# A change to a kernel

A Trainium2 kernel in raw Bass. Each change is traced through the code before it is run; then its result is given, and at the end why.

## The inputs

From the reference program:

~~~python
kernel_name = 'mk_xattn_ffn_d1_seqx_r8_f024b9'
~~~

The reference program's inputs, by name, type and shape:

~~~text
x: float32 [8, 256, 256]
ctx_512: float32 [8, 64, 64]
L0_xattn_Wq: float32 [256, 256]
L0_xattn_Wkv_expand: float32 [512, 64]
L0_xattn_Wout: float32 [256, 256]
L0_ffn_w1: float32 [1024, 256]
L0_ffn_g1: float32 [256]
L0_ffn_w2: float32 [1024, 256]
L0_ffn_g2: float32 [256]
L0_ffn_w3: float32 [256, 1024]
L0_ffn_g3: float32 [1024]
~~~

## The kernel

This version passes the check below. Parts that the changes do not touch are left out, as marked.

~~~python
import concourse.bass as bass
from concourse import mybir
from contextlib import ExitStack
fp32 = mybir.dt.float32
bf16 = mybir.dt.bfloat16
i16 = mybir.dt.int16
ALU = mybir.AluOpType
ACT = mybir.ActivationFunctionType
AX = mybir.AxisListType
P = 128
ROUND = 1.5 * 2.0 ** 23
INT_BIAS = 0x4080
MASKED = -3.0e38
def need(engine, semaphore, value):
    if isinstance(value, int) and value <= 0:
        return
    engine.wait_ge(semaphore, value)
def build_program(nc, x_d, ctx_d, wq_d, wkv_d, wout_d, w1_d, g1_d, w2_d, g2_d, w3_d, g3_d, out_d):
    B, S, D = x_d.shape
    SK, L = ctx_d.shape[1:]
    H = w1_d.shape[0]
    NH = 16
    HD = D // NH
    TB = S // P
    DC = D // P
    HC = H // P
    HPC = NH // DC
    PR = HPC // 2
    BD = TB * D
    NT = B * TB
    WN = H * D // P
    BLK = WN // P
    stack = ExitStack()
    with stack:
        def sb(name, shape, dt=fp32):
            return stack.enter_context(nc.sbuf_tensor(name, shape, dt))
        def bank(name, columns=512):
            return stack.enter_context(nc.psum_tensor(name, [P, columns], fp32))
        def sem(name):
            return stack.enter_context(nc.semaphore(name))
        x_sb = sb("x_sb", [P, NT * D])
        wq_in = sb("wq_in", [P, DC, D])
        wout_in = sb("wout_in", [P, DC, D])
# ... lines 44 to 46 left out
        g12 = sb("g12", [P, 2, D])
# ... lines 48 to 55 left out
        woutT = sb("woutT", [P, DC, D])
# ... lines 57 to 91 left out
        bank4, bank5, bank6, bank7 = bank("bank4"), bank("bank5"), bank("bank6"), bank("bank7")
        halves = (bank6, bank7)
        down_banks = (bank4, bank7)
        x0_in, x_in, wq_ld, ctx_ld, wkv_ld, wout_ld, w_ld, g_ld = map(sem, (
            "x0_in", "x_in", "wq_ld", "ctx_ld", "wkv_ld", "wout_ld", "w_ld", "g_ld"))
        ones_set, const_set, ident_set, cast_set = map(sem, (
            "ones_set", "const_set", "ident_set", "cast_set"))
        wqT_done, ctxT_done, wkvT_done, kT_done, v_done, woutT_done = map(sem, (
            "wqT_done", "ctxT_done", "wkvT_done", "kT_done", "v_done", "woutT_done"))
        wqT_set, ctxT_set, wkvT_set, kT_set, v_set, woutT_set = map(sem, (
            "wqT_set", "ctxT_set", "wkvT_set", "kT_set", "v_set", "woutT_set"))
# ... lines 103 to 106 left out
        scores_done, max_ready, shifted, probs_ready, sums_ready, recip_ready = map(sem, (
            "scores_done", "max_ready", "shifted", "probs_ready", "sums_ready", "recip_ready"))
# ... lines 109 to 114 left out
        tanh_ready, tern_ready, wT_done, wT_ready = map(sem, (
            "tanh_ready", "tern_ready", "wT_done", "wT_ready"))
        def live(b):
            return not isinstance(b, int) or b < B
        xc = sb("xc", [P, TB, D])
        u = sb("u", [P, TB, 2, D])
        u_max = sb("u_max", [P, TB, 2])
        fb_bn = sb("fb_bn", [P, TB, 6])
        fb_mv = sb("fb_mv", [P, TB, 2])
# ... lines 124 to 129 left out
        qs_x = sb("qs_x", [P, TB, 2])
        dq_x = sb("dq_x", [P, B * TB * 2])
        d2_x = sb("d2_x", [P, B * TB * 2])
        round_c = sb("round_c", [P, 2])
        q_x = sb("q_x", [P, TB, 2, D])
# ... lines 135 to 139 left out
        c_h = sb("c_h", [P, 2, H])
# ... lines 141 to 146 left out
        qs_h = sb("qs_h", [P, 2])
        dq_h = sb("dq_h", [P, 2])
        q_h = sb("q_h", [P, 2, H])
        hT = sb("hT", [P, 2, HC, P], bf16)
        y = sb("y", [P, 2, D])
        b_bn, b_stats, xc_ready, u_ready, b_ve, b_a, u_max_ready = map(sem, (
            "b_bn", "b_stats", "xc_ready", "u_ready", "b_ve", "b_a", "u_max_ready"))
        um_scaled, mx_ready, rmx_ready, qsx_ready, dqx_ready, d2x_ready = map(sem, (
            "um_scaled", "mx_ready", "rmx_ready", "qsx_ready", "dqx_ready", "d2x_ready"))
        qx_ready, xT_done, xqT_ready = map(sem, ("qx_ready", "xT_done", "xqT_ready"))
        up1_done, up2_done, gate_ready, hh_ready, sq_ready, c_ready, cm_ready = map(sem, (
            "up1_done", "up2_done", "gate_ready", "hh_ready", "sq_ready", "c_ready", "cm_ready"))
        ms_ready, r_ready, ah_ready, mh_ready, rmh_ready, qsh_ready, dqh_ready = map(sem, (
            "ms_ready", "r_ready", "ah_ready", "mh_ready", "rmh_ready", "qsh_ready", "dqh_ready"))
        qh_ready, hT_done, hT_ready, down_done, y_ready = map(sem, (
            "qh_ready", "hT_done", "hT_ready", "down_done", "y_ready"))
        stored = (sem("stored_even"), sem("stored_odd"))
        def low_half(ap):
            return ap.bitcast(bf16).rearrange("p (n two) -> p n two", two=2)[:, :, 0]
        def schedule(engine, slot):
            for T in range(1, 2 * TB):
                slot(T, T % TB, T // TB)
            with engine.Fori(2, B - 2) as j:
                for t in range(TB):
                    slot(TB * j + t, t, j)
            for T in range(NT - 2 * TB, NT + 2):
                slot(T, T % TB, T // TB)
        def live_tile(T):
            return not isinstance(T, int) or 0 <= T < NT
        def tile_cols(b, t, n=D):
            return bass.ds(b * BD + t * D, n)
        with nc.Block() as block:
            @block.sync
            def _(sp):
                def load_x(b0, n):
                    return sp.dma_start(
                        x_sb[:, b0 * BD:(b0 + n) * BD].rearrange("p (n d) -> p n d", d=D),
                        x_d[b0:b0 + n].rearrange("b (t p) d -> p (b t) d", p=P))
# ... lines 185 to 196 left out
                def store(T, t):
                    need(sp, y_ready, T + 1)
                    sp.dma_start(out_d.rearrange("b s d -> (b s) d")[bass.ds(T * P, P), :],
                                 y[:, t, :]).then_inc(stored[t], 16)
# ... lines 201 to 206 left out
            def _(pool):
# ... lines 208 to 262 left out
                keys(0)
                pool.wait_ge(v_set, 1)
                values(0)
                norm(1)
                keys(1)
                norm(2)
                pool.wait_ge(v_set, 4)
                def iteration(j):
                    if live(j + 3):
                        norm(j + 3)
                    if live(j + 2):
                        keys(j + 2)
                    if live(j + 1):
                        values(j + 1)
                def factor(b):
                    need(pool, b_stats, b + 1)
                    g.tensor_tensor(out=fb_ve[:], in0=fb_mv[:, :, 1], in1=one_eps[:], op=ALU.mult).then_inc(b_ve, 1)
                    need(pool, b_ve, 2 * b + 1)
                    g.tensor_tensor(out=fb_ve[:], in0=fb_ve[:], in1=eps_eps[:], op=ALU.add).then_inc(b_ve, 1)
                    need(pool, b_ve, 2 * b + 2)
                    g.tensor_tensor(out=fb_a[:], in0=fb_ve[:], in1=neg_half[:], op=ALU.pow).then_inc(b_a, 1)
                def scaled(b):
                    need(pool, xc_ready, b + 1)
                    need(pool, qx_ready, 2 * b)
                    for t in range(TB):
                        last = g.tensor_tensor(out=u[:, t, :, :],
                                               in0=xc[:, t, :].unsqueeze(1).to_broadcast([P, 2, D]),
                                               in1=g12[:], op=ALU.mult)
                    last.then_inc(u_ready, 1)
                def root(T, t):
                    need(pool, ms_ready, T + 1)
                    g.tensor_tensor(out=r_h[:, t:t + 1], in0=ms_h[:, t:t + 1], in1=neg_half[:, 0:1],
                                    op=ALU.pow).then_inc(r_ready, 1)
                    need(pool, r_ready, T + 1)
                    g.tensor_tensor(out=a_h[:, t:t + 1], in0=r_h[:, t:t + 1], in1=dq_x[:, bass.ds(2 * T + 1, 1)],
                                    op=ALU.mult).then_inc(ah_ready, 1)
                def gained(T, t):
                    need(pool, hh_ready, T + 1)
                    g.tensor_tensor(out=c_h[:, t, :], in0=hh[:, t, :], in1=g3b[:], op=ALU.mult).then_inc(c_ready, 1)
                def slot(T, t, b):
                    if live_tile(T):
                        gained(T, t)
                        root(T, t)
                    if t == 1 and live(b + 2):
                        factor(b + 2)
                        scaled(b + 2)
                iteration(0)
                with pool.Fori(1, 4) as j:
                    iteration(j)
                iteration(4)
                iteration(5)
                pool.wait_ge(g_ld, 48)
                factor(0)
                scaled(0)
                iteration(6)
                factor(1)
                scaled(1)
                slot(0, 0, 0)
                schedule(pool, slot)
            @block.tensor
            def _(pe):
                def transpose(out, in_, n=P):
                    return nc.tensor.matmul(out, in_, ident[0:n, 0:n], is_transpose=True, start=True, stop=True)
                pe.wait_ge(ident_set, 1)
                def square_T(bank_, w):
                    for kc in range(DC):
                        for oc in range(DC):
                            last = transpose(bank_[:, (kc * DC + oc) * P:(kc * DC + oc + 1) * P],
                                             w[:, oc, kc * P:(kc + 1) * P])
                    return last
                def values_of(b):
                    for n in range(2):
                        last = nc.tensor.matmul((bank4 if b % 4 == 0 else bank7)[:, n * D:(n + 1) * D], ctxT[:, b + n, :, :],
                                                wkvT[:, D:2 * D], start=True, stop=True)
                    last.then_inc(v_done, 1)
                def normT(b):
                    need(pe, n_ready, b + 1)
                    for kc in range(DC):
                        for t in range(TB):
                            last = transpose(bank6[:, kc * S + t * P:kc * S + (t + 1) * P],
                                             nrm[:, t, kc * P:(kc + 1) * P])
                    last.then_inc(nT_done, 1)
# ... lines 345 to 352 left out
                def scores(b):
                    need(pe, shifted, 2 * b)
                    for c in range(DC):
                        nc.tensor.matmul(wide[:, c * 512:(c + 1) * 512], ident_h[:], mask_h[:],
                                         start=True, stop=False)
                    need(pe, qT_ready, b + 1)
                    need(pe, kp_ready, b + 1)
                    for t in range(TB):
                        for c in range(DC):
                            n = t * DC + c
                            last = nc.tensor.matmul(wide[:, n * 512:(n + 1) * 512], qT[:, c, t * P:(t + 1) * P],
                                                    k_diag[:, c, :, :], start=(t == 1), stop=True)
                        last.then_inc(scores_done, 1)
                def probs_T(b, t):
                    need(pe, probs_ready, 2 * b + t + 1)
                    if t == 0 and live(b + 2):
                        need(pe, nT_ready, b + 3)
                    for g in range(2):
                        if t == 1:
                            need(pe, pT_ready, 4 * b + g + 1)
                        for i in range(PR):
                            n = g * PR + i
                            last = transpose(halves[g][:, i * P:(i + 1) * P], probs[:, t, n * P:(n + 1) * P])
                        last.then_inc(pT_done, 1)
                def weigh(b):
                    need(pe, pT_ready, 4 * b + 4)
                    need(pe, vp_ready, b + 1)
                    need(pe, bank4_free, b + 1)
                    for c in range(DC):
                        for r in range(PR):
                            last = nc.tensor.matmul(bank4[32 * r:32 * r + 32, c * S:(c + 1) * S],
                                                    v_pair[:, c * PR + r, :, :], probsT[:, c * PR + r, :],
                                                    start=True, stop=True)
                    last.then_inc(pv_done, 1)
                def recip_T(b):
                    need(pe, recip_wide, b + 1)
                    if live(b + 2):
                        need(pe, qT_ready, b + 3)
                    for c in range(DC):
                        for t in range(TB):
                            last = transpose(bank5[:, c * S + t * P:c * S + (t + 1) * P], recip_w[:, t, c * P:(c + 1) * P])
                    last.then_inc(rT_done, 1)
                def project(b):
                    need(pe, attnT_ready, b + 1)
                    for t in range(TB):
                        for c in range(DC):
                            last = nc.tensor.matmul(bank4[:, t * D:(t + 1) * D], attnT[:, c, t * P:(t + 1) * P],
                                                    woutT[:, c, :], start=(c == 0), stop=(c == DC - 1))
                    last.then_inc(wo_done, 1)
                def weights_T(i):
                    need(pe, tern_ready, i + 1)
                    for n in range(BLK):
                        last = nc.tensor.matmul(wide[:].bitcast(bf16)[:, n * P:(n + 1) * P],
                                                w_tern[:, n * P:(n + 1) * P], ident_h[:],
                                                is_transpose=True, start=True, stop=True)
                    last.then_inc(wT_done, 1)
# ... lines 409 to 435 left out
                pe.wait_ge(v_set, 2)
                values_of(4)
                values_of(6)
                pe.wait_ge(wout_ld, 16)
                square_T(bank6, wout_in).then_inc(woutT_done, 1)
                pe.wait_ge(woutT_set, 1)
                normT(2)
                def iteration(j, i=None):
                    first = isinstance(j, int) and j == 0
                    if live(j + 1):
                        scores(j + 1)
                    if first:
                        pe.wait_ge(v_set, 4)
                    probs_T(j, 0)
                    if not first:
                        project(j - 1)
                    probs_T(j, 1)
                    if live(j + 2):
                        query(j + 2)
                    weigh(j)
                    if i is not None:
                        need(pe, shifted, 2 * j + 4)
                        weights_T(i)
                    recip_T(j)
                    if live(j + 3):
                        normT(j + 3)
                    if i is not None:
                        need(pe, wT_ready, i + 1)
# ... lines 464 to 471 left out
                def transposed(bank_, q, n):
                    return nc.tensor.matmul(bank_[:].bitcast(bf16)[:, n * P:(n + 1) * P], low_half(q), ident_h[:],
                                            is_transpose=True, start=True, stop=True)
                def tokens_T(b):
                    need(pe, xqT_ready, b)
                    for t in range(TB):
                        need(pe, qx_ready, 2 * b + t + 1)
                        for w in range(2):
                            for c in range(DC):
                                last = transposed(bank6, q_x[:, t, w, c * P:(c + 1) * P], (t * 2 + w) * DC + c)
                    last.then_inc(xT_done, 1)
                def up(T, t, b):
                    for w, done in ((0, up1_done), (1, up2_done)):
                        if w == 0:
                            need(pe, xqT_ready, b + 1)
                            need(pe, gate_ready, T)
                        else:
                            need(pe, hh_ready, T)
                        w_cols = wT[:, w * WN:(w + 1) * WN].rearrange("p (n c k) -> p n c k", c=DC, k=P)
                        for n in range(H // 512):
                            for c in range(DC):
                                last = nc.tensor.matmul(wide[:, (w * 2 + n) * 512:(w * 2 + n + 1) * 512],
                                                        xqT[:, t, w, c, :], w_cols[:, 4 * n:4 * n + 4, c, :],
                                                        start=(c == 0), stop=(c == DC - 1))
                        last.then_inc(done, 1)
                def hidden_T(T, t):
                    need(pe, qh_ready, T + 1)
                    for n in range(HC):
                        last = transposed(bank5, q_h[:, t, n * P:(n + 1) * P], n)
                    last.then_inc(hT_done, 1)
                def down(T, t):
                    need(pe, hT_ready, T + 1)
                    need(pe, y_ready, T - 1)
                    w_cols = wT[:, 2 * WN:3 * WN].rearrange("p (o n k) -> p n o k", o=DC, k=P)
                    for n in range(HC):
                        last = nc.tensor.matmul(down_banks[t][:, 0:D], hT[:, t, n, :], w_cols[:, n, :, :],
                                                start=(n == 0), stop=(n == HC - 1))
                    last.then_inc(down_done, 1)
                def slot(T, t, b):
                    if live_tile(T + 1):
                        up(T + 1, 1 - t, b + t)
                    if live_tile(T - 1):
                        hidden_T(T - 1, 1 - t)
                    if t == 0 and live(b + 1):
                        tokens_T(b + 1)
                    if live_tile(T - 1):
                        down(T - 1, 1 - t)
                iteration(6)
                tokens_T(0)
                need(pe, xqT_ready, 1)
                probs_T(7, 0)
                project(6)
                probs_T(7, 1)
                need(pe, shifted, 2 * B)
                up(0, 0, 0)
                weigh(7)
                recip_T(7)
                slot(0, 0, 0)
                project(7)
                need(pe, bank4_free, B + 1)
                schedule(pe, slot)
            @block.scalar
            def _(act):
                a = nc.scalar
                def normalise(b):
                    need(act, nb_done, 2 * b + 2)
                    need(act, nT_done, b)
                    for t in range(TB):
                        last = a.activation(nrm[:, t, :], x_sb[:, tile_cols(b, t)], ACT.Identity,
                                            scale=ln_rstd[:, t:t + 1], bias=ln_nb[:, t:t + 1])
                    last.then_inc(n_ready, 1)
                def norm_T_copy(b):
                    need(act, nT_done, b + 1)
                    a.copy(nT[:].rearrange("p c s -> p (c s)"), bank6[:]).then_inc(nT_ready, 1)
                def query_copy(b):
                    need(act, q_done, b + 1)
                    need(act, scores_done, 2 * b)
                    a.copy(qT[:].rearrange("p c s -> p (c s)"), bank5[:]).then_inc(qT_ready, 1)
                def probs_T_copy(b, t):
                    for g in range(2):
                        need(act, pT_done, 4 * b + 2 * t + g + 1)
                        a.copy(probsT[:, g * PR:(g + 1) * PR, t * P:(t + 1) * P],
                               halves[g][:].rearrange("p (n s) -> p n s", s=P)).then_inc(pT_ready, 1)
                def recip_widen(b):
                    need(act, recip_ready, b + 1)
                    a.copy(recip_w[:].rearrange("p t (n d) -> p (t n) d", d=HD),
                           recip[:].rearrange("p t n -> p (t n)").unsqueeze(2).to_broadcast(
                               [P, TB * NH, HD])).then_inc(recip_wide, 1)
                def recip_T_copy(b):
                    need(act, rT_done, b + 1)
                    a.copy(recipT[:].rearrange("p c s -> p (c s)"), bank5[:]).then_inc(rT_ready, 1)
                def exponentials(b, t):
                    need(act, shifted, 2 * b + t + 1)
                    a.activation(probs[:, t, :], probs[:, t, :], ACT.Exp).then_inc(probs_ready, 1)
                def abs_sums(i):
                    a.activation(wT[:, bass.ds(i * WN, WN)], w_in[:, bass.ds(i * WN, WN)], ACT.Abs,
                                 accum_out=abs_sum[:, bass.ds(i, 1)]).then_inc(abs_done, 1)
                def weight_tanh(i):
                    a.activation(w_tanh[:], w_in[:, bass.ds(i * WN, WN)], ACT.Tanh,
                                 scale=w_inv[:, bass.ds(i, 1)]).then_inc(tanh_ready, 1)
                act.dma_start(wq_in[:], wq_d.rearrange("(n p) l -> p n l", p=P)).then_inc(wq_ld, 16)
                normalise(0)
                norm_T_copy(0)
                query_copy(0)
                act.wait_ge(kT_done, 1)
                a.copy(kT[:, 1, :], wide[:, 1536:2048]).then_inc(kT_set, 1)
                act.wait_ge(x_in, 16)
                normalise(1)
                norm_T_copy(1)
                query_copy(1)
                for n, bank_ in ((4, bank4), (6, bank7)):
                    act.wait_ge(v_done, n // 2 + 1)
                    a.copy(v_all[:, n:n + 2, :].rearrange("p b d -> p (b d)"), bank_[:]).then_inc(v_set, 1)
                exponentials(0, 0)
                act.wait_ge(woutT_done, 1)
                a.copy(woutT[:].rearrange("p c s -> p (c s)"), bank6[:]).then_inc(woutT_set, 1)
                exponentials(0, 1)
                normalise(2)
                def iteration(j, meanwhile=None):
                    if not isinstance(j, int) or j:
                        recip_T_copy(j - 1)
                    if live(j + 2):
                        norm_T_copy(j + 2)
                    if meanwhile is not None:
                        meanwhile()
                    recip_widen(j)
                    probs_T_copy(j, 0)
                    probs_T_copy(j, 1)
                    if live(j + 3):
                        normalise(j + 3)
                    if live(j + 2):
                        query_copy(j + 2)
                    if live(j + 1):
                        exponentials(j + 1, 0)
                        exponentials(j + 1, 1)
                def all_abs_sums():
                    act.wait_ge(w_ld, 48)
                    for i in range(3):
                        abs_sums(i)
                iteration(0, all_abs_sums)
                act.wait_ge(inv_ready, 1)
                with act.Fori(1, 4) as j:
                    iteration(j, lambda: weight_tanh(j - 1))
                iteration(4)
                act.wait_ge(ln_in, 1)
                a.activation(w_ln[:], w_ln[:], ACT.Ln).then_inc(ln_out, 1)
                iteration(5)
                act.wait_ge(const_set, 3)
                def quantise(b):
                    need(act, u_ready, b + 1)
                    need(act, qsx_ready, b + 1)
                    need(act, xT_done, b)
                    for t in range(TB):
                        for w in range(2):
                            last = a.activation(q_x[:, t, w, :], u[:, t, w, :], ACT.Identity,
                                                scale=qs_x[:, t, w:w + 1], bias=round_c[:, 0:1])
                        last.then_inc(qx_ready, 1)
                def tokens_T_copy(b):
                    need(act, xT_done, b + 1)
                    need(act, up2_done, 2 * b)
                    a.activation(xqT[:].rearrange("p t w c k -> p (t w c k)"), bank6[:].bitcast(i16), ACT.Identity,
                                 bias=round_c[:, 1:2]).then_inc(xqT_ready, 1)
                def silu(T, t, b):
                    need(act, up1_done, T + 1)
                    need(act, dqx_ready, b + 1)
                    a.activation(gate[:, t, :], wide[:, 0:H], ACT.Silu,
                                 scale=dq_x[:, bass.ds(2 * T, 1)]).then_inc(gate_ready, 1)
                def square(T, t):
                    need(act, hh_ready, T + 1)
                    a.activation(sq_junk[:], hh[:, t, :], ACT.Square,
                                 accum_out=sum_sq[:, t:t + 1]).then_inc(sq_ready, 1)
                def hidden_T_copy(T, t):
                    need(act, hT_done, T + 1)
                    a.activation(hT[:, t, :, :].rearrange("p n k -> p (n k)"), bank5[:].bitcast(i16), ACT.Identity,
                                 bias=round_c[:, 1:2]).then_inc(hT_ready, 1)
                def slot(T, t, b):
                    if t == 1 and live(b + 1):
                        tokens_T_copy(b + 1)
                    if live_tile(T):
                        square(T, t)
                    if live_tile(T + 1):
                        silu(T + 1, 1 - t, b + t)
                    if t == 0 and live(b + 1):
                        quantise(b + 1)
                    if live_tile(T - 1):
                        hidden_T_copy(T - 1, 1 - t)
                iteration(6, lambda: quantise(0))
                tokens_T_copy(0)
                iteration(7)
                silu(0, 0, 0)
                recip_T_copy(7)
                slot(0, 0, 0)
                schedule(act, slot)
            @block.vector
            def _(dve):
                v = nc.vector
                def measure(b):
                    need(dve, stats_done, b)
                    need(dve, nb_done, 2 * b)
                    for t in range(TB):
                        v.bn_stats(ln_bn[:, t, :], x_sb[:, tile_cols(b, t)]).then_inc(bn_done, 1)
                    need(dve, bn_done, 2 * b + 2)
                def aggregate(b):
                    for t in range(TB):
                        last = v.bn_aggr(ln_mv[:, t, :], ln_bn[:, t, :])
                    last.then_inc(stats_done, 1)
                def by_head(ap, t):
                    return ap[:].rearrange("p (t n k) -> p t n k", t=TB, k=SK)[:, t, :, :]
# ... lines 680 to 689 left out
                def sums(b, between=None):
                    for t in range(TB):
                        if t == 1 and between is not None:
                            between()
                        need(dve, probs_ready, 2 * b + t + 1)
                        v.tensor_reduce(out=row_sum[:, t, :], in_=probs[:, t, :].rearrange("p (n k) -> p n k", k=SK),
                                        op=ALU.add, axis=AX.X).then_inc(sums_ready, 1)
                    need(dve, sums_ready, 2 * b + 2)
                    v.reciprocal(recip[:], row_sum[:]).then_inc(recip_ready, 1)
                def divide(b):
                    need(dve, pv_done, b + 1)
                    need(dve, rT_ready, b + 1)
                    v.tensor_tensor(attnT[:].rearrange("p c s -> p (c s)"), bank4[:],
                                    recipT[:].rearrange("p c s -> p (c s)"), ALU.mult).then_inc(attnT_ready, 1)
                def residual(b):
                    need(dve, wo_done, b + 1)
                    cols = bass.ds(b * BD, BD)
                    v.tensor_tensor(x_sb[:, cols], bank4[:], x_sb[:, cols], ALU.add).then_inc(bank4_free, 1)
                def ternary(i):
                    need(dve, tanh_ready, i + 1)
                    v.tensor_scalar(w_tern[:], w_tanh[:], ROUND, ROUND, ALU.add, ALU.subtract).then_inc(tern_ready, 1)
                def weights_T_copy(i):
                    need(dve, wT_done, i + 1)
                    v.tensor_copy(wT[:, bass.ds(i * WN, WN)], wide[:].bitcast(bf16)[:, 0:WN]).then_inc(wT_ready, 1)
# ... lines 714 to 745 left out
                def iteration(j, i=None, meanwhile=None):
                    first = isinstance(j, int) and j == 0
                    if not first:
                        divide(j - 1)
                    sums(j)
                    if i is not None:
                        ternary(i)
                    if meanwhile is not None:
                        meanwhile()
                    if live(j + 3):
                        measure(j + 3)
                    if live(j + 1):
                        maximum(j + 1, 0)
                    if live(j + 3):
                        aggregate(j + 3)
                    if live(j + 1):
                        maximum(j + 1, 1)
                    if not first:
                        residual(j - 1)
                    if live(j + 1):
                        shift(j + 1, 0)
                        shift(j + 1, 1)
                    if i is not None:
                        weights_T_copy(i)
# ... lines 770 to 772 left out
                def step(instruction):
                    steps[0] += 1
                    instruction.then_inc(ws_step, 1)
                    dve.wait_ge(ws_step, steps[0])
# ... lines 777 to 791 left out
                v.scalar_tensor_tensor(out=w_ln[:], in0=w_s[:], scalar=1.0, in1=one_minus, op0=ALU.add,
                                       op1=ALU.mult).then_inc(ln_in, 1)
                def measure_sum(b):
                    need(dve, b_stats, b)
                    for t in range(TB):
                        v.bn_stats(fb_bn[:, t, :], x_sb[:, tile_cols(b, t)]).then_inc(b_bn, 1)
                    need(dve, b_bn, 2 * b + 2)
                def centre(b):
                    for t in range(TB):
                        last = v.bn_aggr(fb_mv[:, t, :], fb_bn[:, t, :])
                    last.then_inc(b_stats, 1)
                    need(dve, b_stats, b + 1)
                    for t in range(TB):
                        last = v.tensor_scalar(xc[:, t, :], x_sb[:, tile_cols(b, t)], fb_mv[:, t, 0:1], None,
                                               ALU.subtract)
                    last.then_inc(xc_ready, 1)
                def token_max(b):
                    need(dve, u_ready, b + 1)
                    v.tensor_reduce(out=u_max[:], in_=u[:], op=ALU.max, axis=AX.X,
                                    apply_absolute_value=True).then_inc(u_max_ready, 1)
                def scales_1(b):
                    need(dve, b_a, b + 1)
                    need(dve, u_max_ready, b + 1)
                    v.tensor_tensor(m_x[:], u_max[:], fb_a[:].unsqueeze(2).to_broadcast([P, TB, 2]),
                                    ALU.mult).then_inc(um_scaled, 1)
                def scales_2(b):
                    need(dve, um_scaled, b + 1)
                    v.tensor_scalar(m_x[:], m_x[:], 1e-4, None, ALU.max).then_inc(mx_ready, 1)
                def scales_3(b):
                    need(dve, mx_ready, b + 1)
                    v.reciprocal(rm_x[:], m_x[:]).then_inc(rmx_ready, 1)
                    v.tensor_tensor(dq_x[:, bass.ds(b * 2 * TB, 2 * TB)].rearrange("p (t w) -> p t w", w=2), m_x[:],
                                    w_ath[:, 0:2].unsqueeze(1).to_broadcast([P, TB, 2]),
                                    ALU.mult).then_inc(dqx_ready, 1)
                def scales_4(b):
                    cols = bass.ds(b * 2 * TB, 2 * TB)
                    need(dve, rmx_ready, b + 1)
                    v.scalar_tensor_tensor(out=qs_x[:], in0=rm_x[:], scalar=127.0,
                                           in1=fb_a[:].unsqueeze(2).to_broadcast([P, TB, 2]), op0=ALU.mult,
                                           op1=ALU.mult).then_inc(qsx_ready, 1)
                    need(dve, dqx_ready, b + 1)
                    v.scalar_tensor_tensor(out=d2_x[:, cols], in0=dq_x[:, cols], scalar=1.0 / H, in1=dq_x[:, cols],
                                           op0=ALU.mult, op1=ALU.mult).then_inc(d2x_ready, 1)
                def gated(T, t):
                    need(dve, gate_ready, T + 1)
                    need(dve, up2_done, T + 1)
                    v.tensor_tensor(hh[:, t, :], gate[:, t, :], wide[:, H:2 * H], ALU.mult).then_inc(hh_ready, 1)
                def mean_square(T, t):
                    need(dve, sq_ready, T + 1)
                    v.tensor_scalar(ms_h[:, t:t + 1], sum_sq[:, t:t + 1], d2_x[:, bass.ds(2 * T + 1, 1)], 1e-8,
                                    ALU.mult, ALU.add).then_inc(ms_ready, 1)
                def hidden_max(T, t):
                    need(dve, c_ready, T + 1)
                    v.tensor_reduce(out=c_max[:, t:t + 1], in_=c_h[:, t, :], op=ALU.max, axis=AX.X,
                                    apply_absolute_value=True).then_inc(cm_ready, 1)
# ... lines 847 to 851 left out
                def hidden_recip(T, t):
                    one = slice(t, t + 1)
                    need(dve, mh_ready, T + 1)
                    v.reciprocal(rm_h[:, one], m_h[:, one]).then_inc(rmh_ready, 1)
                    v.tensor_scalar(dq_h[:, one], m_h[:, one], w_ath[:, 2:3], None, ALU.mult).then_inc(dqh_ready, 1)
                def hidden_scale(T, t):
                    one = slice(t, t + 1)
                    need(dve, rmh_ready, T + 1)
                    v.tensor_scalar(qs_h[:, one], rm_h[:, one], a_h[:, one], 127.0, ALU.mult, ALU.mult).then_inc(qsh_ready, 1)
                def quantise(T, t):
                    need(dve, qsh_ready, T + 1)
                    need(dve, hT_done, T - 1)
                    v.tensor_scalar(q_h[:, t, :], c_h[:, t, :], qs_h[:, t:t + 1], ROUND + INT_BIAS, ALU.mult,
                                    ALU.add).then_inc(qh_ready, 1)
                def finish(T, t, b):
                    need(dve, down_done, T + 1)
                    need(dve, dqh_ready, T + 1)
                    need(dve, stored[t], 16 * b)
                    v.scalar_tensor_tensor(out=y[:, t, :], in0=down_banks[t][:, 0:D], scalar=dq_h[:, t:t + 1],
                                           in1=x_sb[:, bass.ds(T * D, D)], op0=ALU.mult,
                                           op1=ALU.add).then_inc(y_ready, 1)
                def slot(T, t, b):
                    front = t == 0 and live(b + 1)
                    if live_tile(T):
                        gated(T, t)
                    if live_tile(T - 1):
                        hidden_clip(T - 1, 1 - t)
                    if front:
                        token_max(b + 1)
                    if t == 1 and live(b + 2):
                        measure_sum(b + 2)
                    if live_tile(T - 1):
                        hidden_recip(T - 1, 1 - t)
                    if live_tile(T - 2):
                        finish(T - 2, t, b - 1)
                    if front:
                        scales_1(b + 1)
                    if t == 1 and live(b + 2):
                        centre(b + 2)
                    if live_tile(T - 1):
                        hidden_scale(T - 1, 1 - t)
                        if front:
                            scales_2(b + 1)
                        quantise(T - 1, 1 - t)
                    elif front:
                        scales_2(b + 1)
                    if front:
                        scales_3(b + 1)
                    if live_tile(T):
                        mean_square(T, t)
                    if front:
                        scales_4(b + 1)
                    if live_tile(T):
                        hidden_max(T, t)
                def front_end(b):
                    token_max(b)
                    scales_1(b)
                    scales_2(b)
                    scales_3(b)
                    scales_4(b)
                def log_branch():
                    dve.wait_ge(ln_out, 1)
                    step(v.tensor_scalar(log, w_ln[:], 0.5, None, ALU.mult))
                    step(v.tensor_tensor(diff, poly, log, ALU.subtract))
                    step(v.tensor_tensor(diff, diff, small, ALU.mult))
                    step(v.tensor_tensor(w_ath[:], log, diff, ALU.add))
                    v.tensor_scalar(w_ath[:], w_ath[:], 1.0 / 127, None, ALU.mult).then_inc(ath_ready, 1)
                iteration(5, meanwhile=log_branch)
                measure_sum(0)
                centre(0)
                dve.wait_ge(ath_ready, 1)
                iteration(6, meanwhile=lambda: front_end(0))
                measure_sum(1)
                centre(1)
                divide(6)
                sums(7)
                residual(6)
                slot(0, 0, 0)
                divide(7)
                residual(7)
                schedule(dve, slot)
_INS = ["x", "ctx_512", "L0_xattn_Wq", "L0_xattn_Wkv_expand", "L0_xattn_Wout", "L0_ffn_w1", "L0_ffn_g1",
        "L0_ffn_w2", "L0_ffn_g2", "L0_ffn_w3", "L0_ffn_g3"]
def kernel(**inputs):
# ... lines 936 to 940 left out
    for name in _INS:
        a = np.ascontiguousarray(inputs[name])
        arrays[f"in_{name}"] = a
        args.append(nc.dram_tensor(f"in_{name}", a.shape, mybir.dt.from_np(a.dtype), kind="ExternalInput").ap())
    out = nc.dram_tensor("out", inputs["x"].shape, fp32, kind="ExternalOutput").ap()
# ... lines 946 to 949 left out
~~~

## The check

Each version is built for the chip and then run in the instruction-level simulator with its race detector on. The run must end, and the outputs must be finite and agree with the reference within bounds. A version can fail by a data race, a semaphore race, a deadlock, NaN or inf, wrong values, a read of memory that it has not written, or a refusal by the build. The simulator fills memory that was never written with NaN and refuses most reads of bytes that still belong to an earlier tile.

## Change 1, to the kernel above

~~~diff
--- before.py
+++ after.py
@@ -116,7 +116,6 @@
             "tanh_ready", "tern_ready", "wT_done", "wT_ready"))
         def live(b):
             return not isinstance(b, int) or b < B
-        xc = sb("xc", [P, TB, D])
         u = sb("u", [P, TB, 2, D])
         u_max = sb("u_max", [P, TB, 2])
         fb_bn = sb("fb_bn", [P, TB, 6])
@@ -149,8 +148,8 @@
         q_h = sb("q_h", [P, 2, H])
         hT = sb("hT", [P, 2, HC, P], bf16)
         y = sb("y", [P, 2, D])
-        b_bn, b_stats, xc_ready, u_ready, b_ve, b_a, u_max_ready = map(sem, (
-            "b_bn", "b_stats", "xc_ready", "u_ready", "b_ve", "b_a", "u_max_ready"))
+        b_bn, b_stats, u_ready, b_ve, b_a, u_max_ready = map(sem, (
+            "b_bn", "b_stats", "u_ready", "b_ve", "b_a", "u_max_ready"))
         um_scaled, mx_ready, rmx_ready, qsx_ready, dqx_ready, d2x_ready = map(sem, (
             "um_scaled", "mx_ready", "rmx_ready", "qsx_ready", "dqx_ready", "d2x_ready"))
         qx_ready, xT_done, xqT_ready = map(sem, ("qx_ready", "xT_done", "xqT_ready"))
@@ -281,14 +280,6 @@
                     g.tensor_tensor(out=fb_ve[:], in0=fb_ve[:], in1=eps_eps[:], op=ALU.add).then_inc(b_ve, 1)
                     need(pool, b_ve, 2 * b + 2)
                     g.tensor_tensor(out=fb_a[:], in0=fb_ve[:], in1=neg_half[:], op=ALU.pow).then_inc(b_a, 1)
-                def scaled(b):
-                    need(pool, xc_ready, b + 1)
-                    need(pool, qx_ready, 2 * b)
-                    for t in range(TB):
-                        last = g.tensor_tensor(out=u[:, t, :, :],
-                                               in0=xc[:, t, :].unsqueeze(1).to_broadcast([P, 2, D]),
-                                               in1=g12[:], op=ALU.mult)
-                    last.then_inc(u_ready, 1)
                 def root(T, t):
                     need(pool, ms_ready, T + 1)
                     g.tensor_tensor(out=r_h[:, t:t + 1], in0=ms_h[:, t:t + 1], in1=neg_half[:, 0:1],
@@ -305,7 +296,6 @@
                         root(T, t)
                     if t == 1 and live(b + 2):
                         factor(b + 2)
-                        scaled(b + 2)
                 iteration(0)
                 with pool.Fori(1, 4) as j:
                     iteration(j)
@@ -313,10 +303,8 @@
                 iteration(5)
                 pool.wait_ge(g_ld, 48)
                 factor(0)
-                scaled(0)
                 iteration(6)
                 factor(1)
-                scaled(1)
                 slot(0, 0, 0)
                 schedule(pool, slot)
             @block.tensor
@@ -436,15 +424,12 @@
                 pe.wait_ge(v_set, 2)
                 values_of(4)
                 values_of(6)
-                pe.wait_ge(wout_ld, 16)
-                square_T(bank6, wout_in).then_inc(woutT_done, 1)
-                pe.wait_ge(woutT_set, 1)
-                normT(2)
                 def iteration(j, i=None):
                     first = isinstance(j, int) and j == 0
                     if live(j + 1):
                         scores(j + 1)
                     if first:
+                        normT(2)
                         pe.wait_ge(v_set, 4)
                     probs_T(j, 0)
                     if not first:
@@ -457,6 +442,10 @@
                         need(pe, shifted, 2 * j + 4)
                         weights_T(i)
                     recip_T(j)
+                    if first:
+                        pe.wait_ge(wout_ld, 16)
+                        square_T(bank6, wout_in).then_inc(woutT_done, 1)
+                        pe.wait_ge(woutT_set, 1)
                     if live(j + 3):
                         normT(j + 3)
                     if i is not None:
@@ -496,6 +485,7 @@
                         last.then_inc(done, 1)
                 def hidden_T(T, t):
                     need(pe, qh_ready, T + 1)
+                    need(pe, hT_ready, T)
                     for n in range(HC):
                         last = transposed(bank5, q_h[:, t, n * P:(n + 1) * P], n)
                     last.then_inc(hT_done, 1)
@@ -508,14 +498,14 @@
                                                 start=(n == 0), stop=(n == HC - 1))
                     last.then_inc(down_done, 1)
                 def slot(T, t, b):
+                    if t == 1 and live(b + 1):
+                        tokens_T(b + 1)
+                    if live_tile(T - 2):
+                        down(T - 2, t)
                     if live_tile(T + 1):
                         up(T + 1, 1 - t, b + t)
                     if live_tile(T - 1):
                         hidden_T(T - 1, 1 - t)
-                    if t == 0 and live(b + 1):
-                        tokens_T(b + 1)
-                    if live_tile(T - 1):
-                        down(T - 1, 1 - t)
                 iteration(6)
                 tokens_T(0)
                 need(pe, xqT_ready, 1)
@@ -583,8 +573,6 @@
                     act.wait_ge(v_done, n // 2 + 1)
                     a.copy(v_all[:, n:n + 2, :].rearrange("p b d -> p (b d)"), bank_[:]).then_inc(v_set, 1)
                 exponentials(0, 0)
-                act.wait_ge(woutT_done, 1)
-                a.copy(woutT[:].rearrange("p c s -> p (c s)"), bank6[:]).then_inc(woutT_set, 1)
                 exponentials(0, 1)
                 normalise(2)
                 def iteration(j, meanwhile=None):
@@ -604,11 +592,14 @@
                     if live(j + 1):
                         exponentials(j + 1, 0)
                         exponentials(j + 1, 1)
-                def all_abs_sums():
+                def first_abs_sums():
                     act.wait_ge(w_ld, 48)
-                    for i in range(3):
-                        abs_sums(i)
-                iteration(0, all_abs_sums)
+                    abs_sums(0)
+                iteration(0, first_abs_sums)
+                abs_sums(1)
+                abs_sums(2)
+                act.wait_ge(woutT_done, 1)
+                a.copy(woutT[:].rearrange("p c s -> p (c s)"), bank6[:]).then_inc(woutT_set, 1)
                 act.wait_ge(inv_ready, 1)
                 with act.Fori(1, 4) as j:
                     iteration(j, lambda: weight_tanh(j - 1))
@@ -617,15 +608,11 @@
                 a.activation(w_ln[:], w_ln[:], ACT.Ln).then_inc(ln_out, 1)
                 iteration(5)
                 act.wait_ge(const_set, 3)
-                def quantise(b):
-                    need(act, u_ready, b + 1)
-                    need(act, qsx_ready, b + 1)
-                    need(act, xT_done, b)
-                    for t in range(TB):
-                        for w in range(2):
-                            last = a.activation(q_x[:, t, w, :], u[:, t, w, :], ACT.Identity,
-                                                scale=qs_x[:, t, w:w + 1], bias=round_c[:, 0:1])
-                        last.then_inc(qx_ready, 1)
+                def quantise(T, t):
+                    need(act, qsh_ready, T + 1)
+                    need(act, hT_done, T - 1)
+                    a.activation(q_h[:, t, :], c_h[:, t, :], ACT.Identity, scale=qs_h[:, t:t + 1],
+                                 bias=round_c[:, 0:1]).then_inc(qh_ready, 1)
                 def tokens_T_copy(b):
                     need(act, xT_done, b + 1)
                     need(act, up2_done, 2 * b)
@@ -645,17 +632,17 @@
                     a.activation(hT[:, t, :, :].rearrange("p n k -> p (n k)"), bank5[:].bitcast(i16), ACT.Identity,
                                  bias=round_c[:, 1:2]).then_inc(hT_ready, 1)
                 def slot(T, t, b):
+                    if live_tile(T - 2):
+                        hidden_T_copy(T - 2, t)
                     if t == 1 and live(b + 1):
                         tokens_T_copy(b + 1)
                     if live_tile(T):
                         square(T, t)
                     if live_tile(T + 1):
                         silu(T + 1, 1 - t, b + t)
-                    if t == 0 and live(b + 1):
-                        quantise(b + 1)
                     if live_tile(T - 1):
-                        hidden_T_copy(T - 1, 1 - t)
-                iteration(6, lambda: quantise(0))
+                        quantise(T - 1, 1 - t)
+                iteration(6)
                 tokens_T_copy(0)
                 iteration(7)
                 silu(0, 0, 0)
@@ -792,19 +779,20 @@
                 v.scalar_tensor_tensor(out=w_ln[:], in0=w_s[:], scalar=1.0, in1=one_minus, op0=ALU.add,
                                        op1=ALU.mult).then_inc(ln_in, 1)
                 def measure_sum(b):
-                    need(dve, b_stats, b)
                     for t in range(TB):
                         v.bn_stats(fb_bn[:, t, :], x_sb[:, tile_cols(b, t)]).then_inc(b_bn, 1)
                     need(dve, b_bn, 2 * b + 2)
-                def centre(b):
+                def aggregate_sum(b):
                     for t in range(TB):
                         last = v.bn_aggr(fb_mv[:, t, :], fb_bn[:, t, :])
                     last.then_inc(b_stats, 1)
+                def centre(b):
                     need(dve, b_stats, b + 1)
                     for t in range(TB):
-                        last = v.tensor_scalar(xc[:, t, :], x_sb[:, tile_cols(b, t)], fb_mv[:, t, 0:1], None,
-                                               ALU.subtract)
-                    last.then_inc(xc_ready, 1)
+                        last = v.scalar_tensor_tensor(
+                            out=u[:, t, :, :], in0=x_sb[:, tile_cols(b, t)].unsqueeze(1).to_broadcast([P, 2, D]),
+                            scalar=fb_mv[:, t, 0:1], in1=g12[:], op0=ALU.subtract, op1=ALU.mult)
+                    last.then_inc(u_ready, 1)
                 def token_max(b):
                     need(dve, u_ready, b + 1)
                     v.tensor_reduce(out=u_max[:], in_=u[:], op=ALU.max, axis=AX.X,
@@ -832,6 +820,14 @@
                     need(dve, dqx_ready, b + 1)
                     v.scalar_tensor_tensor(out=d2_x[:, cols], in0=dq_x[:, cols], scalar=1.0 / H, in1=dq_x[:, cols],
                                            op0=ALU.mult, op1=ALU.mult).then_inc(d2x_ready, 1)
+                def quantise(b):
+                    need(dve, qsx_ready, b + 1)
+                    need(dve, xT_done, b)
+                    for t in range(TB):
+                        for w in range(2):
+                            last = v.tensor_scalar(q_x[:, t, w, :], u[:, t, w, :], qs_x[:, t, w:w + 1],
+                                                   ROUND + INT_BIAS, ALU.mult, ALU.add)
+                        last.then_inc(qx_ready, 1)
                 def gated(T, t):
                     need(dve, gate_ready, T + 1)
                     need(dve, up2_done, T + 1)
@@ -858,11 +854,6 @@
                     one = slice(t, t + 1)
                     need(dve, rmh_ready, T + 1)
                     v.tensor_scalar(qs_h[:, one], rm_h[:, one], a_h[:, one], 127.0, ALU.mult, ALU.mult).then_inc(qsh_ready, 1)
-                def quantise(T, t):
-                    need(dve, qsh_ready, T + 1)
-                    need(dve, hT_done, T - 1)
-                    v.tensor_scalar(q_h[:, t, :], c_h[:, t, :], qs_h[:, t:t + 1], ROUND + INT_BIAS, ALU.mult,
-                                    ALU.add).then_inc(qh_ready, 1)
                 def finish(T, t, b):
                     need(dve, down_done, T + 1)
                     need(dve, dqh_ready, T + 1)
@@ -880,27 +871,26 @@
                         token_max(b + 1)
                     if t == 1 and live(b + 2):
                         measure_sum(b + 2)
+                        aggregate_sum(b + 2)
                     if live_tile(T - 1):
                         hidden_recip(T - 1, 1 - t)
+                    if front:
+                        scales_1(b + 1)
+                    if live_tile(T - 1):
+                        hidden_scale(T - 1, 1 - t)
+                    if front:
+                        scales_2(b + 1)
                     if live_tile(T - 2):
                         finish(T - 2, t, b - 1)
-                    if front:
-                        scales_1(b + 1)
-                    if t == 1 and live(b + 2):
-                        centre(b + 2)
-                    if live_tile(T - 1):
-                        hidden_scale(T - 1, 1 - t)
-                        if front:
-                            scales_2(b + 1)
-                        quantise(T - 1, 1 - t)
-                    elif front:
-                        scales_2(b + 1)
                     if front:
                         scales_3(b + 1)
                     if live_tile(T):
                         mean_square(T, t)
                     if front:
                         scales_4(b + 1)
+                        quantise(b + 1)
+                    if t == 1 and live(b + 2):
+                        centre(b + 2)
                     if live_tile(T):
                         hidden_max(T, t)
                 def front_end(b):
@@ -909,6 +899,7 @@
                     scales_2(b)
                     scales_3(b)
                     scales_4(b)
+                    quantise(b)
                 def log_branch():
                     dve.wait_ge(ln_out, 1)
                     step(v.tensor_scalar(log, w_ln[:], 0.5, None, ALU.mult))
@@ -917,11 +908,15 @@
                     step(v.tensor_tensor(w_ath[:], log, diff, ALU.add))
                     v.tensor_scalar(w_ath[:], w_ath[:], 1.0 / 127, None, ALU.mult).then_inc(ath_ready, 1)
                 iteration(5, meanwhile=log_branch)
+                dve.wait_ge(g_ld, 48)
                 measure_sum(0)
+                aggregate_sum(0)
                 centre(0)
                 dve.wait_ge(ath_ready, 1)
-                iteration(6, meanwhile=lambda: front_end(0))
+                iteration(6)
+                front_end(0)
                 measure_sum(1)
+                aggregate_sum(1)
                 centre(1)
                 divide(6)
                 sums(7)
~~~

### Trace

1. The hunks, in order.
- Setup: drops `xc` and `xc_ready`; SBUF use shrinks.
- Pool: drops `scaled` (the `u` writer, with its waits on `xc_ready` and `qx_ready`); `factor`, `root` and `gained` stay.
- PE prologue: `square_T(bank6, wout_in)` moves to after `recip_T(0)`, and `normT(2)` moves to after `scores(1)`.
- PE FFN: `hidden_T` gains `need(pe, hT_ready, T)`; `down` runs one slot later; `tokens_T` moves to t == 1.
- ACT prologue: the `woutT` copy and `abs_sums(1)`, `abs_sums(2)` move behind `iteration(0)`.
- ACT FFN: takes over `quantise(T, t)` (reads `c_h`, `qs_h`; writes `q_h`), gives up `quantise(b)`, and does `hidden_T_copy(T - 2, t)` first.
- DVE: `aggregate_sum` is split off, `centre` writes `u` directly, DVE does `quantise(b)`, and the slot is reordered with a new `g_ld` wait.

2. Bank6 in the prologue. Is `normT(2)` ordered against the reads of bank6? `norm_T_copy(1)` is the last reader. The PE wait sits in `query`, which is left out, but the old `square_T` stood on the same point. After it, `probs_T(0, 0)` has `need(pe, nT_ready, b + 3)` before overwriting bank6. `square_T` follows `weigh(0)`, whose `need(pe, pT_ready, 4 * b + 4)` covers both ACT reads of bank6. `normT(3)` follows `pe.wait_ge(woutT_set, 1)`. Bank6 is ordered.

3. Can that `woutT_set` wait hang? ACT must finish `iteration(0)`. There `query_copy(2)` needs `scores_done` 2 and `q_done` 3, and `exponentials(1, 1)` needs `shifted` 4, which DVE makes from `scores(1)`. PE has issued `scores(1)` and `query(2)` before the wait. `abs_sums` waits for nothing new. The lines that consume `abs_done` are left out, so whether they sit inside `iteration(0)` is not visible. The first reader of `woutT`, `project(0)`, comes in iteration 1.

4. New `centre` on DVE. `in0` is x broadcast to [P, 2, D], `in1=g12[:]` is [P, 2, D], and the output `u[:, t, :, :]` is [P, 2, D], with a [P, 1] scalar. All are in SBUF and fp32, so the shapes agree. `g12` is loaded before the read: `dve.wait_ge(g_ld, 48)`. The scalar `fb_mv` is covered by `need(dve, b_stats, b + 1)`.

5. Overwrites around `u` and `fb_mv`. Does `centre(b+2)` overwrite `u` too early? DVE `quantise(b+1)` raises `qx_ready`, PE `tokens_T(b+1)` waits for it, ACT `tokens_T_copy(b+1)` follows and precedes `square(T, t)`, and DVE `mean_square(T, t)` waits for `sq_ready` before `centre(b+2)`. At the start `centre(1)` follows waits on later DVE instructions (`b_bn` 4, `b_stats` 2); DVE is strict FIFO, and those later completions stand behind `quantise(0)`. For `fb_mv`, `aggregate_sum(2)` in slot 1 follows `scales_1(1)` in slot 0, which waits for `b_a` 2, raised after Pool read `fb_mv`. The removed `need(dve, b_stats, b)` is met by the wait in the previous `centre`.

6. Start-up of the FFN. PE `tokens_T(0)` needs `qx_ready` 1 and 2. DVE raises them in `front_end(0)` after `iteration(6)`, which needs only PE's iteration 6 and ACT's iteration 6. Pool's `factor(0)` raises `b_a` 1. ACT waits for `xT_done` 1 in `tokens_T_copy(0)`. No cycle appears.

7. Steady slots, progress at T = 4. PE: `down(2)` needs `hT_ready` 3, from ACT `hidden_T_copy(2)`, first in ACT slot 4, which needs `hT_done` 3 from PE slot 3. `up(5)` needs `gate_ready` 5 (ACT slot 3) and `hh_ready` 5 (DVE slot 4, `gated(4)`). `hidden_T(3)` needs `qh_ready` 4 from ACT slot 4, after `silu(5)`, which needs `up1_done` 6 from that same `up(5)`, issued before `hidden_T(3)`. DVE `finish(2)` needs `down_done` 3. For `hidden_T(3)`, `need(pe, hT_ready, 3)` protects bank5 from being overwritten before the read of tile 2. At the end, slot NT+1 has `hidden_T_copy(NT-1)`, `down(NT-1)` and `finish(NT-1)`. Progress is fine.

8. New ACT read of `c_h` and `qs_h`. The value is ready: `need(act, qsh_ready, T + 1)`, with `qs_h` computed behind `c_ready`. `q_h` overwriting: `need(act, hT_done, T - 1)` covers the PE read of tile T-2. The bias column 0 is the one previously used for the same constant, and `act.wait_ge(const_set, 3)` remains.

9. Who may overwrite `c_h` while ACT reads it? ACT `quantise(0, 0)` reads `c_h[:, 0, :]` in ACT slot 1. Pool `gained(2, 0)` writes `c_h[:, 0, :]` in Pool slot 2, with the single wait `need(pool, hh_ready, T + 1)`, i.e. `hh_ready` 3, raised by DVE `gated(2)`. That one waits for `gate_ready` 3 and `up2_done` 3.
- `gate_ready` 3 comes from `silu(2)`. In ACT slot 1 the order is `tokens_T_copy(1)`, `square(1)`, `silu(2)`, then `quantise(0)`. So `silu(2)` completing says nothing about `quantise(0)`.
- `up2_done` 3 comes from PE `up(2)` in PE slot 1, issued before `hidden_T(0)`, the instruction that waits for `qh_ready` 1. `up(2)` needs `xqT_ready` 2, `gate_ready` 2 and `hh_ready` 2, none later than `quantise(0)`.

10. Is there another path? DVE's slot 1 waits before `gated(2)` include `sq_ready` 2 (`square(1)`, ahead of `quantise(0)` on ACT) and `c_ready` 2; `finish(-1)` is not live. `hidden_clip(0)` is partly left out, but it precedes `hidden_recip(0)` and `hidden_scale(0)`, whose `qsh_ready` 1 lets ACT `quantise(0)` start, so a wait there for its completion would be a cycle. Pool's own earlier waits include `ms_ready` 2 in `root(1)` and `b_stats` 3 in `factor(2)`; `aggregate_sum(2)` does not depend on ACT `quantise(0)`. No edge from `qh_ready` 1 reaches Pool before `gained(2)`.

11. A middle trip, T = 10: ACT slot 9 ends with `quantise(8)` after `silu(10)`. DVE's `finish(7)` depends on `down(7)`, hence on `quantise(7)`, not 8. `gained(10)` overwrites the half that `quantise(8)` reads. The gap recurs for every tile from 2 on. Before the change, DVE itself did the read in slot T-1, ahead of `gated(T)`, so `hh_ready` covered it; moving the read to ACT lost this.

12. Neighbouring buffers. `qs_h[:, t]` is rewritten by `hidden_scale(T)` in DVE slot T+1, after `gated(T+1)`, which needs `silu(T+1)`, after `quantise(T-2)` on ACT: ordered. `hT[:, t]` is rewritten after `hT_done` T-1, issued behind `down(T-4)`: ordered. `xqT` is covered by `need(act, up2_done, 2 * b)`.

13. Weighing. Shapes, space, progress and values hold on the printed lines. The fault is the unordered pair ACT read / Pool write on `c_h`. Typical timing may keep them apart, since DVE has several operations between `hidden_scale(0)` and `gated(2)`, so values may be right, but a race detector that goes by semaphore order should report it, first at tile 2. The forecast is a data race.

Verdict before the run: it fails with a data race (chance of passing: 14 in 100).

### Result

The version failed with a data race.

~~~text
RaceCondition: Single-core race (core 0)
WRITE(c_h) without proper synchronization with prior op READ(c_h) which is Activation instruction #116, but this WRITE is only synchronized with Activation instructions through #115.
Prior Instruction I-1477 : ACT Activation wait:S[qsh_ready]>=1 out=[dt.float32@q_h_set:[[2048, 128], [1, 1024]]] in=[dt.float32@c_h_set:[[2048, 128], [1, 1024]], dt.float32@round_c_set:[[2, 128], [1, 1]], dt.float32@qs_h_set:[[2, 128], [1, 1]], 0] func=ActivationFunctionType.Identity  update:S[qh_ready]++1
Current Instruction I-274 :  PL TensorTensor wait:S[hh_ready]>=3 out=[dt.float32@c_h_set:[[2048, 128], [1, 1024]]] in=[dt.float32@hh_set:[[2048, 128], [1, 1024]], dt.float32@g3b_set:[[1024, 128], [1, 1024]]] op=AluOpType.mult  update:S[c_ready]++1
~~~

## Trying a fix

Step 9 found this fault. The READ is `quantise(0, 0)` on ACT (I-1477, Activation #116, `qsh_ready` 1); the WRITE is Pool `gained(2, 0)` (I-274, `hh_ready` 3), covered only through #115. Pool must wait for the reader's own `qh_ready`: tile T-2 raises it to T-1.

~~~diff
--- before.py
+++ after.py
@@ -290,4 +290,5 @@
                 def gained(T, t):
                     need(pool, hh_ready, T + 1)
+                    need(pool, qh_ready, T - 1)
                     g.tensor_tensor(out=c_h[:, t, :], in0=hh[:, t, :], in1=g3b[:], op=ALU.mult).then_inc(c_ready, 1)
                 def slot(T, t, b):
~~~

`qh_ready` T-1 means `quantise(T - 2)` has finished its read of the half that `gained(T)` overwrites, in the prologue, the loop and the tail alike. That read sits in ACT slot T-1 and needs `qsh_ready` T-1, fed by `root(T - 2)` in Pool slot T-2, so no cycle is seen. The count is one per tile. The remaining risk is a later race that the early stop at tile 2 hid; the other reused halves traced as ordered. Chance of passing: 88 in 100.

The patched version passed the check.

The run confirms that the wait closes the reported pair and that no other fault shows; the patched version was not run on a chip. The patch cures the fault. It gives up only the overlap of `gained(T)` with the read by `quantise(T - 2)`. "Pool must wait for the reader's own `qh_ready`" is too strong: `need(dve, qh_ready, T - 1)` ahead of the multiply in `gated` would let `hh_ready` carry the order.

## Why change 1 failed

The deciding rule is in the code and the message: the overwrite must be ordered behind the read's completion, through the reader's own count, that of a later compute instruction on the reader's engine, or an explicit drain there. Before the change the read was on DVE, ahead of `gated(T)` in DVE's own order, so `hh_ready` covered it. The Trainium skill's architecture overview calls unsynchronised concurrent access by independent engines a real hazard, so a chip is exposed to wrong quantised values.

The trace in hindsight. The forecast before the first run was right, and step 9 decided it.

Step 3 is false where it says `query_copy(2)` "needs `scores_done` 2". The code has `need(act, scores_done, 2 * b)`, which is 4 at b = 2, reached with `scores(1)`; progress still holds.

Step 12 is false in "`hT[:, t]` is rewritten after `hT_done` T-1, issued behind `down(T-4)`". `hidden_T_copy(T, t)` waits for `hT_done` T+1, and PE issues `down(T-2)`, the reader concerned, before `hidden_T(T)`. The buffer is ordered.

Step 3 left the `abs_done` consumers open and step 2 used the left-out `query`; the patched version ran to its end with no fault at either. Step 10 inferred that `hidden_clip` holds no such wait, and the message bears this out.

To carry over. When a read of a reused buffer moves to another engine, recheck the wait of whoever overwrites those bytes: the semaphore it used may have covered the old reader only through that engine's own order. Follow it to the exact instruction on the new engine, since it can stop one instruction before the moved read.
